# A change to a kernel

A Trainium2 kernel in Tile for eight cores. Each change is traced through the code before it is run; then its result is given, and at the end why.

## The inputs

From the reference program:

~~~python
kernel_name = 'mk_macaron_d1_jaxref_r4_947964'
~~~

The reference program's inputs, by name, type and shape, before any split over the cores:

~~~text
L0_attn_x: bfloat16 [1, 4096, 256]
L0_attn_w_q: bfloat16 [256, 256]
L0_attn_w_k: bfloat16 [256, 256]
L0_attn_w_v: bfloat16 [256, 256]
L0_attn_w_o: bfloat16 [256, 256]
L0_ffn_w_gate: bfloat16 [704, 256]
L0_ffn_w_up: bfloat16 [704, 256]
L0_ffn_w_down: bfloat16 [256, 704]
~~~

## The kernel

This version passes the check below.

~~~python
import numpy as np
import ml_dtypes
import concourse.bass as bass
from concourse import mybir
F32 = mybir.dt.float32
BF = mybir.dt.bfloat16
I16 = mybir.dt.int16
ACT = mybir.ActivationFunctionType
ALU = mybir.AluOpType
AX = mybir.AxisListType
RG = [list(range(8))]
T = 512
NT = 4
E = 256
NI = 704
A_Q = float(128.0 * np.log2(np.e) / 4.0)
LN2_128 = float(np.log(2.0) / 128.0)
U_GAP = float(72.0 * 128.0 * np.log2(np.e))
U_ROUND = 1.006
INV_MAX = 1e30
INV_MIN = 1e-37
I_OFF = float(127 * 128 - 75.017)
R_GROUP = 44
G_ON_DVE = 8
LAG_A, LAG_E, LAG_G = 3, 4, 8
N_L, N_B, N_M = 4, 13, 18
def input_shard_spec():
    m = ("core_a", "core_b", "hbm")
    return {
        "L0_attn_x": (None, m, None),
        "L0_ffn_w_gate": (m, None),
        "L0_ffn_w_up": (m, None),
        "L0_ffn_w_down": (m, None),
    }
def _tables():
    i = np.arange(8, dtype=np.float64)
    ang = (10000.0 ** (2.0 * i / 16.0)).astype(np.float32)
    th = (np.arange(4096, dtype=np.float32)[:, None] * ang[None, :]).astype(np.float32)
    cos = np.cos(th.astype(np.float64)).astype(np.float32).T
    sin = np.sin(th.astype(np.float64)).astype(np.float32).T
    C = np.zeros((128, 4096), np.float32)
    S = np.zeros((128, 4096), np.float32)
    for j in range(4):
        C[32 * j:32 * j + 8] = cos
        C[32 * j + 8:32 * j + 16] = cos
        C[32 * j + 16] = 1.0
        S[32 * j:32 * j + 8] = -sin
        S[32 * j + 8:32 * j + 16] = sin
    CS = np.stack([C, S], 1).reshape(128, 2, 8, 512).transpose(2, 0, 1, 3)
    return np.ascontiguousarray(CS)
def _consts():
    perm = np.zeros((128, 2, 2, 128), np.float32)
    for g2 in range(2):
        for j in range(4):
            for d in range(16):
                src = 2 * d if d < 8 else 2 * (d - 8) + 1
                base = (4 * g2 + j) * 16
                perm[base + src, 0, g2, 32 * j + d] = 1
                perm[base + (src ^ 1), 1, g2, 32 * j + d] = 1
    ident = np.eye(128, dtype=np.float32)
    sel = np.zeros((128, 128), np.float32)
    ones = np.zeros((128, 128), np.float32)
    for j in range(4):
        sel[32 * j:32 * j + 16, 32 * j + 16] = 1
        ones[32 * j + 16, 0] = 1
    return np.concatenate([perm.reshape(128, 512), ident, sel, ones], 1).astype(ml_dtypes.bfloat16)
def kernel(tc, ins, outs):
    nc = tc.nc
    x_in = ins["L0_attn_x"]
    out = outs[0]
    pid = nc.sync.partition_id()
    cs_dram = nc.inline_tensor(_tables(), name="rope_cs")
    const_dram = nc.inline_tensor(_consts(), name="sel_consts")
    from contextlib import ExitStack
    es = ExitStack()
    with es:
        P1 = es.enter_context(tc.sbuf_pool(name="persist", bufs=1))
        def tl(shape, dt, name):
            return P1.tile(shape, dt, name=name)
        xb = tl([128, NT, E], BF, "xb")
        x1 = tl([128, NT, E], F32, "x1")
        cst = tl([128, 896], BF, "cst")
        cs = tl([128, 2, T], F32, "cs")
        eps = tl([128, 1], F32, "eps")
        tiny = tl([128, 1], F32, "tiny")
        wall = tl([128, 8, 608], BF, "wall")
        wqT = tl([128, 2, 2, 2, 2, 128], BF, "wqT")
        wkT = tl([128, 2, 2, 2, 2, 128], BF, "wkT")
        wvT = tl([128, 2, E], BF, "wvT")
        woT = tl([128, 4, E], BF, "woT")
        kv = [tl([128, 8, 1026], BF, "kv%d" % g) for g in range(4)]
        kvo = tl([128, 4, 1026], BF, "kvo")
        qT = [tl([128, T], BF, "qT%d" % g) for g in range(4)]
        ysb = [tl([128, T], BF, "ysb%d" % g) for g in range(4)]
        km = tl([128, 4], F32, "km")
        rtall = tl([128, 4, 4, 4], F32, "rtall")
        perm = cst[:, 0:512]
        ident = cst[:, 512:640]
        sel = cst[:, 640:768]
        nc.sync.dma_start(out=xb[:], in_=x_in[0].rearrange("(t p) c -> p t c", p=128))
        wraw = tl([128, 688], BF, "wraw")
        nc.gpsimd.memset(wraw[64:128, 0:512], 0.0)
        nc.scalar.dma_start(out=wraw[0:88, 0:256], in_=ins["L0_ffn_w_gate"][:, :])
        nc.scalar.dma_start(out=wraw[0:88, 256:512], in_=ins["L0_ffn_w_up"][:, :])
        nc.scalar.dma_start(out=wraw[:, 512:688], in_=ins["L0_ffn_w_down"][:, :].rearrange("r (q c) -> (r q) c", q=4))
        nc.sync.dma_start(out=cst[:], in_=const_dram[:, :])
        wl = {}
        for n in ("q", "k", "v", "o"):
            wl[n] = tl([128, 2, E], BF, "wl_" + n)
            nc.sync.dma_start(out=wl[n][:], in_=ins["L0_attn_w_" + n][:, :].rearrange("(h p) c -> p h c", p=128))
        nc.sync.dma_start(out=cs[:], in_=cs_dram[bass.ds(pid, 1), :, :, :].rearrange("o p a c -> p (o a) c"))
        nc.vector.memset(eps[:], 1e-5)
        onecol = tl([128, 1], F32, "onecol")
        zw = tl([128, 32], BF, "zw")
        nc.gpsimd.memset(zw[:], 0.0)
        identf = tl([128, 128], F32, "identf")
        sel4 = tl([128, 4], F32, "sel4")
        nc.vector.tensor_copy(onecol[:], cst[:, 768:769])
        nc.vector.tensor_copy(identf[:], ident)
        nc.vector.tensor_copy(sel4[:], ident.rearrange("p (j d) -> p j d", d=32)[:, :, 16])
        nc.vector.memset(tiny[:], 1e-18)
        def quant(pool, src, dst, p, nb, tag, gp=True, srcf=None):
            n = nb * 16
            am = pool.tile([128, nb], F32, name=tag + "am")
            sc = pool.tile([128, nb], F32, name=tag + "sc")
            iv = pool.tile([128, nb], F32, name=tag + "iv")
            xn = pool.tile([128, nb, 16], F32, name=tag + "xn")
            pw = pool.tile([128, n], I16, name=tag + "pw")
            cm = pool.tile([128, nb, 16], BF, name=tag + "cm")
            tt = pool.tile([128, nb, 16], BF, name=tag + "tt")
            nc.vector.tensor_reduce(am[:p], src, AX.X, ALU.max, apply_absolute_value=True)
            nc.vector.tensor_scalar(sc[:p], am[:p], 1.0 / 6.0, 1e-12, ALU.mult, ALU.max)
            nc.vector.reciprocal(iv[:p], sc[:p])
            nc.vector.tensor_scalar(iv[:p], iv[:p], 1.0 - 1.2e-7, None, ALU.mult)
            e2 = nc.gpsimd if gp else nc.vector
            e2.tensor_tensor(xn[:p], src, iv[:p].unsqueeze(2).to_broadcast([p, nb, 16]), ALU.mult)
            hi = xn[:p].rearrange("p a b -> p (a b)").bitcast(I16).rearrange("p (n two) -> p n two", two=2)[:, :, 1]
            nc.vector.tensor_scalar(pw[:p], hi, 0x7F80, None, ALU.bitwise_and)
            cmf = cm[:p].rearrange("p a b -> p (a b)")
            nc.vector.tensor_scalar(cmf, pw[:p].bitcast(BF), 1.0, 96.0, ALU.max, ALU.mult)
            nc.vector.tensor_tensor(tt[:p], xn[:p], cm[:p], ALU.add)
            nc.vector.tensor_tensor(tt[:p], tt[:p], cm[:p], ALU.subtract)
            e2.tensor_tensor(dst, tt[:p], sc[:p].unsqueeze(2).to_broadcast([p, nb, 16]), ALU.mult)
        def layernorm(pool, src, dst, tiles, tag):
            n = len(tiles)
            st = pool.tile([128, n, 6], F32, name=tag + "st")
            mv = pool.tile([128, n, 2], F32, name=tag + "mv")
            rs = pool.tile([128, n], F32, name=tag + "rs")
            for i, t in enumerate(tiles):
                nc.vector.bn_stats(st[:, i, :], src[:, t, :])
                nc.vector.bn_aggr(mv[:, i, :], st[:, i, :])
            nc.scalar.activation(rs[:], mv[:, :, 1], ACT.Ln, bias=eps[:])
            last_act[0] = nc.scalar.activation(rs[:], rs[:], ACT.Exp, scale=-0.5)
            for i, t in enumerate(tiles):
                nc.vector.tensor_scalar(dst[:, i, :], src[:, t, :], mv[:, i, 0:1], rs[:, i:i + 1], ALU.subtract, ALU.mult)
        last_act = [None]
        preload = [True]
        def load_set(name):
            if not preload[0]:
                return
            if last_act[0] is None:
                nc.scalar.preload_act_table_set(name)
            else:
                with tc.issue_after(last_act[0].ins):
                    nc.scalar.preload_act_table_set(name)
        def ffn(pool, pp, src, tag, finish, before=None):
            xqT = pool.tile([128, NT, 2, 128], BF, name=tag + "xqT", bufs=1)
            for hf in range(2):
                tiles = (2 * hf, 2 * hf + 1)
                if before is not None:
                    for t in tiles:
                        before(t)
                xl = pool.tile([128, 2, 256], F32, name=tag + "xl")
                xq = pool.tile([128, 2, 256], BF, name=tag + "xq")
                layernorm(pool, src, xl, tiles, tag)
                quant(pool, xl[:].rearrange("p t (a b) -> p (t a) b", b=16), xq[:].rearrange("p t (a b) -> p (t a) b", b=16), 128, 32, tag + "q")
                tp = pp.tile([128, 2, 2, 128], BF, name="tp")
                for i in range(2):
                    for eh in range(2):
                        nc.tensor.transpose(tp[:, i, eh, :], xq[:, i, eh * 128:eh * 128 + 128], ident)
                nc.scalar.copy(xqT[:, 2 * hf:2 * hf + 2].rearrange("p t a b -> p (t a b)"), tp[:].rearrange("p t a b -> p (t a b)"))
            load_set("silu_and_others")
            for t in range(NT):
                h = pool.tile([128, 2, 352], F32, name=tag + "h")
                for hh in range(2):
                    pg = pp.tile([128, 352], F32, name="pg", bufs=2)
                    pu = pp.tile([128, 352], F32, name="pu", bufs=2)
                    for dst_, off in ((pg, 0), (pu, 176)):
                        for eh in range(2):
                            nc.tensor.matmul(dst_[:], xqT[:, t, eh, :],
                                             wall[:, 4 * hh:4 * hh + 4, off + 88 * eh:off + 88 * eh + 88],
                                             start=eh == 0, stop=eh == 1)
                    sg = pool.tile([128, 352], F32, name=tag + "sg")
                    last_act[0] = nc.scalar.activation(sg[:], pg[:], ACT.Silu)
                    nc.vector.tensor_tensor(h[:, hh, :], sg[:], pu[:], ALU.mult)
                hq = pool.tile([128, 44, 16], BF, name=tag + "hq")
                hT = pool.tile([88, 8, 128], BF, name=tag + "hT")
                quant(pool, h[:].rearrange("p a (b c) -> p (a b) c", c=16), hq[:], 128, 44, tag + "h")
                tp2 = pp.tile([128, 1024], BF, name="tp2", bufs=1)
                hqf = hq[:].rearrange("p a b -> p (a b)")
                for c in range(8):
                    nc.tensor.transpose(tp2[0:88, c * 128:c * 128 + 128], hqf[:, 88 * c:88 * c + 88], ident)
                nc.scalar.copy(hT[:].rearrange("p a b -> p (a b)"), tp2[0:88, :])
                py = pp.tile([128, 256], F32, name="py", bufs=1)
                for c in range(8):
                    q4, hf = c // 2, c % 2
                    o = 352 + hf * 128 + q4 * 32
                    nc.tensor.matmul(py[:], hT[:, c, :], wall[0:88, :, o:o + 32], start=c == 0, stop=c == 7)
                finish(t, py)
        with tc.sbuf_pool(name="wq_pool", bufs=1, reuse_waits="tile") as wp, tc.psum_pool(name="wq_ps", bufs=2, reuse_waits="tile") as pp:
            wqd = wp.tile([128, 43, 16], BF, name="wqd")
            wf = wp.tile([128, 43, 16], F32, name="wf")
            nc.vector.tensor_copy(wf[:].rearrange("p a b -> p (a b)"), wraw[:])
            quant(wp, wf[:], wqd[:], 128, 43, "w", gp=False)
            wf2 = wqd[:].rearrange("p a b -> p (a b)")
            wT = wp.tile([128, 608], BF, name="wT")
            tp = pp.tile([128, 1024], BF, name="tp")
            for c in range(4):
                nc.tensor.transpose(tp[:, c * 88:c * 88 + 88], wf2[0:88, c * 128:c * 128 + 128], ident[0:88, 0:88])
            for c in range(2):
                nc.tensor.transpose(tp[0:88, 512 + c * 128:640 + c * 128], wf2[:, 512 + 88 * c:600 + 88 * c], ident)
            nc.gpsimd.memset(wT[64:128, 352:608], 0.0)
            nc.scalar.copy(wT[:, 0:352], tp[:, 0:352])
            nc.scalar.copy(wT[0:88, 352:608].rearrange("p (h q r) -> p h q r", h=2, q=4),
                           tp[0:88, 512:768].rearrange("p (h r q) -> p h q r", h=2, q=4))
            with tc.collective(replica_groups=RG, shared_outs=[wall[:]], sems=1) as cc:
                (recv,) = cc.sems
                inc = cc.remote_dma_broadcast_einops(wall[:], wT[:], remote_sem=recv, repeat="R p f -> S p R f")
                cc.wait_inc(recv, inc, acquire=[wall[:]])
            for n, dst in (("k", wkT), ("q", wqT)):
                for eh in range(2):
                    for oh in range(2):
                        ps = pp.tile([128, 512], F32, name="wps")
                        nc.tensor.matmul(ps[:], wl[n][:, oh, eh * 128:eh * 128 + 128], perm, start=True, stop=True)
                        nc.scalar.copy(dst[:, eh, oh].rearrange("p a b c -> p (a b c)"), ps[:])
            for eh in range(2):
                ps = pp.tile([128, 512], F32, name="wps")
                for oh in range(2):
                    nc.tensor.matmul(ps[:, oh * 128:oh * 128 + 128], wl["v"][:, oh, eh * 128:eh * 128 + 128], ident, start=True, stop=True)
                nc.scalar.copy(wvT[:, eh, :], ps[:, 0:256])
            wop = wp.tile([128, 2, 16, 32], BF, name="wop")
            nc.gpsimd.memset(wop[:], 0.0)
            nc.gpsimd.tensor_copy(wop[:, :, :, 0:16], wl["o"][:].rearrange("p h (a b) -> p h a b", b=16))
            for oh in range(2):
                tp3 = pp.tile([128, 1024], BF, name="tp")
                for g in range(4):
                    nc.tensor.transpose(tp3[:, g * 128:g * 128 + 128], wop[:, oh, 4 * g:4 * g + 4, :].rearrange("p a b -> p (a b)"), ident)
                nc.scalar.copy(woT[:, :, oh * 128:oh * 128 + 128], tp3[:, 0:512].rearrange("p (g c) -> p g c", g=4))
        def fin1(t, py):
            nc.vector.scalar_tensor_tensor(x1[:, t, :], py[:], 0.5, xb[:, t, :], ALU.mult, ALU.add)
        load_set("natural_log_exp_and_others")
        with tc.sbuf_pool(name="f1", bufs=2, reuse_waits="tile") as fp, tc.psum_pool(name="f1p", bufs=1, reuse_waits="tile") as pp:
            ffn(fp, pp, xb, "f", fin1)
        mid = ExitStack()
        u2p = mid.enter_context(tc.sbuf_pool(name="u2p", bufs=2, reuse_waits="tile"))
        rq = [u2p.tile([128, T], F32, name="rq%d" % g, bufs=1) for g in range(4)]
        qn = [u2p.tile([128, T], F32, name="qn%d" % g, bufs=1) for g in range(4)]
        with tc.sbuf_pool(name="pr", bufs=2, reuse_waits="tile") as pr, tc.psum_pool(name="prp", bufs=2, reuse_waits="tile") as pp:
            xlT = pr.tile([128, 2, T], BF, name="xlT")
            nc.gpsimd.memset(kvo[:, :, 512:1024], 1.0)
            load_set("natural_log_exp_and_others")
            xla = pr.tile([128, NT, E], BF, name="xl2")
            for hf in range(2):
                layernorm(pr, x1, xla[:, 2 * hf:2 * hf + 2], (2 * hf, 2 * hf + 1), "p")
            for t in range(NT):
                xl = xla[:, t, :]
                tp = pp.tile([128, 256], BF, name="tp")
                for eh in range(2):
                    nc.tensor.transpose(tp[:, eh * 128:eh * 128 + 128], xl[:, eh * 128:eh * 128 + 128], ident)
                nc.scalar.copy(xlT[:, :, t * 128:t * 128 + 128], tp[:].rearrange("p (a b) -> p a b", a=2))
            def proj(w, g, scale, split):
                oh, g2 = g // 2, g % 2
                pa = pp.tile([128, T], F32, name="pa")
                pb = pp.tile([128, T], F32, name="pb")
                for ps, v in ((pa, 0), (pb, 1)):
                    for eh in range(2):
                        nc.tensor.matmul(ps[:], w[:, eh, oh, v, g2, :], xlT[:, eh, :], start=eh == 0, stop=eh == 1)
                r1 = pr.tile([128, T], F32, name="r1")
                r2 = pr.tile([128, T], F32, name="r2")
                nc.vector.scalar_tensor_tensor(r1[:], pa[:], scale, cs[:, 0, :], ALU.mult, ALU.mult)
                if split:
                    r0 = pr.tile([128, T], F32, name="r0")
                    nc.scalar.activation(r0[:], pb[:], ACT.Copy, scale=scale)
                    nc.gpsimd.tensor_tensor(r2[:], r0[:], cs[:, 1, :], ALU.mult)
                else:
                    nc.vector.scalar_tensor_tensor(r2[:], pb[:], scale, cs[:, 1, :], ALU.mult, ALU.mult)
                return r1, r2
            def norm_sq(src):
                sq = pr.tile([128, T], BF, name="sq")
                nc.scalar.activation(sq[:], src, ACT.Square)
                pn = pp.tile([128, T], F32, name="pn", bufs=2)
                nc.tensor.matmul(pn[:], sel, sq[:], start=True, stop=True)
                return pn
            def k_group(g):
                r1, r2 = proj(wkT, g, 1.0, g > 0)
                nc.vector.scalar_tensor_tensor(kvo[:, g, 0:512], r1[:], onecol[:], r2[:], ALU.add, ALU.add)
                pn = norm_sq(kvo[:, g, 0:512])
                nc.vector.tensor_reduce(kvo[:, g, 1024:1026].bitcast(F32), pn[:], AX.X, ALU.max)
            def q_group(g):
                r1, r2 = proj(wqT, g, A_Q, g > 0)
                nc.vector.tensor_tensor(rq[g][:], r1[:], r2[:], ALU.add)
                pn = norm_sq(rq[g][:])
                nc.scalar.activation(qn[g][:], pn[:], ACT.Ln, bias=tiny[:])
                nc.scalar.activation(qn[g][:], qn[g][:], ACT.Exp, scale=0.5)
            def send(cc, g):
                inc = cc.remote_dma_broadcast_einops(kv[g][:], kvo[:, g, :], remote_sem=cc.sems[g], repeat="R p f -> S p R f")
                cc.wait_inc(cc.sems[g], inc, acquire=[kv[g][:]])
            with tc.collective(replica_groups=RG, shared_outs=[kv[g][:] for g in range(4)], sems=4) as cc:
                k_group(0)
                for t in range(NT):
                    pv_ = pp.tile([128, T], F32, name="pb")
                    for eh in range(2):
                        nc.tensor.matmul(pv_[:, 0:256], xlT[:, eh, t * 128:t * 128 + 128], wvT[:, eh, :], start=eh == 0, stop=eh == 1)
                    dst = kvo[:, :, 512 + t * 128:640 + t * 128].rearrange("p g (j d) -> p g j d", d=32)[:, :, :, 0:16]
                    nc.scalar.copy(dst, pv_[:, 0:256].rearrange("p (g j d) -> p g j d", g=4, d=16))
                send(cc, 0)
                q_group(0)
                for g in range(1, 4):
                    k_group(g)
                    send(cc, g)
            for g in range(1, 4):
                q_group(g)
        def shift(g):
            k3 = tl([128, 3], F32, "k3_%d" % g)
            u2 = u2p.tile([128, T], F32, name="u2")
            nc.vector.tensor_reduce(km[:, g:g + 1], kv[g][:, :, 1024:1026].bitcast(F32).rearrange("p r o -> p (r o)"), AX.X, ALU.max)
            nc.scalar.activation(k3[:, 0:1], km[:, g:g + 1], ACT.Ln, bias=tiny[:])
            nc.scalar.activation(k3[:, 0:1], k3[:, 0:1], ACT.Exp, scale=0.5)
            nc.vector.tensor_scalar(k3[:, 1:2], k3[:, 0:1], -U_ROUND, None, ALU.mult)
            nc.vector.tensor_scalar(k3[:, 2:3], k3[:, 0:1], -0.5, None, ALU.mult)
            nc.vector.tensor_scalar(u2[:], qn[g][:], k3[:, 1:2], U_GAP, ALU.mult, ALU.add)
            nc.vector.scalar_tensor_tensor(u2[:], qn[g][:], k3[:, 2:3], u2[:], ALU.mult, ALU.min)
            nc.vector.tensor_tensor(qT[g][:], rq[g][:], u2[:], ALU.add)
        for g in range(4):
            shift(g)
        fl = lambda a: a.rearrange("p a b -> p (a b)")
        def exact_attention():
            with tc.sbuf_pool(name="ex", bufs=2) as ex:
                for g in range(4):
                    mx = ex.tile([128, NT, 4, 8], F32, name="mx")
                    sh = ex.tile([128, NT, 4, 32], F32, name="sh")
                    nc.gpsimd.memset(sh[:].rearrange("p a b c -> p (a b c)"), 0.0)
                    with tc.psum_pool(name="exp", bufs=2) as pp:
                        for t in range(NT):
                            for j in range(4):
                                for R in range(8):
                                    ps = pp.tile([128, T], F32, name="xs")
                                    nc.tensor.matmul(ps[:], qT[g][32 * j:32 * j + 32, t * 128:t * 128 + 128],
                                                     kv[g][32 * j:32 * j + 32, R, 0:512], start=True, stop=True, tile_position=(32 * j, 0))
                                    nc.vector.tensor_reduce(mx[:, t, j, R:R + 1], ps[:], AX.X, ALU.max)
                            nc.vector.tensor_reduce(sh[:, t, :, 16], mx[:, t], AX.X, ALU.max, negate=True)
                        shp = pp.tile([128, T], F32, name="shp", bufs=1)
                        for t in range(NT):
                            nc.tensor.matmul(shp[:, t * 128:t * 128 + 128], sh[:, t].rearrange("p a b -> p (a b)"), identf[:], start=True, stop=True)
                        q2 = ex.tile([128, T], BF, name="q2")
                        nc.vector.tensor_tensor(q2[:], qT[g][:], shp[:], ALU.add)
                    with tc.psum_pool(name="exp2", bufs=2) as pp:
                        pv = pp.tile([128, T], F32, name="pv", bufs=1)
                        for kb in range(32):
                            R, t = kb // 4, kb % 4
                            for jp in range(2):
                                s2 = pp.tile([128, 2, T], F32, name="s2")
                                p = ex.tile([128, 2, T], BF, name="p")
                                for jj in range(2):
                                    j = 2 * jp + jj
                                    nc.tensor.matmul(s2[:, jj, :], kv[g][32 * j:32 * j + 32, R, t * 128:t * 128 + 128],
                                                     q2[32 * j:32 * j + 32, :], start=True, stop=True, tile_position=(32 * j, 0))
                                nc.scalar.activation(fl(p[:]), fl(s2[:]), ACT.Exp, scale=LN2_128)
                                for jj in range(2):
                                    j = 2 * jp + jj
                                    nc.tensor.matmul(pv[32 * j:32 * j + 32, :], kv[g][:, R, 512 + t * 128 + 32 * j:544 + t * 128 + 32 * j],
                                                     p[:, jj, :], start=kb == 0, stop=kb == 31, tile_position=(0, 32 * j))
                        yu = ex.tile([128, T], F32, name="yu")
                        nc.scalar.copy(yu[:], pv[:])
                        lt = pp.tile([128, 4, 4], F32, name="lt", bufs=1)
                        for t in range(NT):
                            nc.tensor.matmul(lt[:, t, :], yu[:, t * 128:t * 128 + 128], sel4[:], start=True, stop=True)
                        rt = ex.tile([128, 16], F32, name="rt")
                        nc.vector.reciprocal(rt[:], fl(lt[:]))
                        rb = ex.tile([128, 4, 128], F32, name="rb")
                        nc.vector.tensor_copy(rb[:].rearrange("p a (b c) -> p (a b) c", c=32), rt[:].unsqueeze(2).to_broadcast([128, 16, 32]))
                        bc = pp.tile([128, T], F32, name="bc", bufs=1)
                        for t in range(NT):
                            nc.tensor.matmul(bc[:, t * 128:t * 128 + 128], rb[:, t], identf[:], start=True, stop=True)
                        nc.vector.tensor_tensor(ysb[g][:], yu[:], bc[:], ALU.mult)
        with tc.sbuf_pool(name="at", bufs=1, reuse_waits="tile") as at, tc.psum_pool(name="atp", bufs=1, reuse_waits="tile") as pp, \
                tc.manual_schedule(engines={mybir.EngineType.PE}):
            pvt, nterm, done = {}, {}, {}
            norm_state = {}
            def pv_round(items):
                for g, kb, j, rhs in items:
                    if g not in pvt:
                        pvt[g] = pp.tile([128, T], F32, name="pv", bufs=2)
                    R, t = kb // 4, kb % 4
                    c = done.get((g, j), 0)
                    done[(g, j)] = c + 1
                    nc.tensor.matmul(pvt[g][32 * j:32 * j + 32, :], kv[g][:, R, 512 + t * 128 + 32 * j:544 + t * 128 + 32 * j], rhs,
                                     start=c == 0, stop=c + 1 == nterm[(g, j)], tile_position=(0, 32 * j))
            nt = {}
            def norm_step(g, st, r, last):
                n = r - st[0]
                steps = {}
                if last:
                    steps = {0: [("y", 0), ("l", range(4)), ("b", range(4)), ("m", 0)]}
                else:
                    steps = {0: [("y", 0)], N_M: [("m", 0)]}
                    for t in range(NT):
                        steps[N_L + t] = [("l", [t])]
                        steps.setdefault(N_B + t, []).append(("b", [t]))
                for what, ts in steps.get(n, []):
                    if what == "y":
                        yu = nt["y"] = at.tile([128, T], F32, name="yu", bufs=2)
                        nc.scalar.copy(yu[:], pvt[g][:])
                    elif what == "l":
                        yu = nt["y"]
                        if 0 in ts:
                            nt["l"] = pp.tile([128, 4, 4], F32, name="pv", bufs=2)
                        for t in ts:
                            nc.tensor.matmul(nt["l"][:, t, :], yu[:, t * 128:t * 128 + 128], sel4[:], start=True, stop=True)
                        if 3 in ts:
                            rt = rtall[:, g].rearrange("p a b -> p (a b)")
                            nc.vector.reciprocal(rt, nt["l"][:].rearrange("p a b -> p (a b)"))
                            rb = nt["r"] = at.tile([128, 4, 4, 32], F32, name="rb", bufs=1)
                            (nc.vector if last else nc.gpsimd).tensor_copy(rb[:].rearrange("p a b c -> p (a b) c"), rt.unsqueeze(2).to_broadcast([128, 16, 32]))
                    elif what == "b":
                        if 0 in ts:
                            nt["b"] = pp.tile([128, T], F32, name="pv", bufs=2)
                        for t in ts:
                            nc.tensor.matmul(nt["b"][:, t * 128:t * 128 + 128], nt["r"][:, t].rearrange("p b c -> p (b c)"), identf[:], start=True, stop=True)
                    else:
                        nc.vector.tensor_tensor(ysb[g][:], nt["y"][:], nt["b"][:], ALU.mult)
                        st[1] = 3
            rounds = []
            for g in range(4):
                nxt = [0, 0]
                for i in range(R_GROUP):
                    a = (0, 1, 1, 0)[i % 4]
                    units = [(nxt[a], a, False)]
                    nxt[a] += 1
                    if i % 2 and i < R_GROUP - 4:
                        units.append((nxt[1 - a], 1 - a, True))
                        nxt[1 - a] += 1
                    rounds.append((g, units))
                    for _, jp, is_d in units:
                        for jj in range(2):
                            k_ = (g, 2 * jp + jj)
                            nterm[k_] = nterm.get(k_, 0) + (2 if is_d else 1)
                assert nxt == [32, 32]
            ready = [[], []]
            ng = 0
            nr = len(rounds)
            r = 0
            while r < nr or any(ready) or not (len(norm_state) == 4 and all(st[1] == 3 for st in norm_state.values())):
                if r < nr:
                    g, units = rounds[r]
                    tiles = []
                    for kb, jp, is_d in units:
                        tiles.append(pp.tile([128, 2, T], F32, name="sd" if is_d else "sa", bufs=1 if is_d else 2))
                    for (kb, jp, is_d), st_ in zip(units, tiles):
                        R, t = kb // 4, kb % 4
                        for jj in range(2):
                            j = 2 * jp + jj
                            nc.tensor.matmul(st_[:, jj, :], kv[g][32 * j:32 * j + 32, R, t * 128:t * 128 + 128],
                                             qT[g][32 * j:32 * j + 32, :], start=True, stop=True, tile_position=(32 * j, 0))
                    for (kb, jp, is_d), st_ in zip(units, tiles):
                        if is_d:
                            ii = at.tile([128, 2, T], I16, name="ii", bufs=4)
                            pe = at.tile([128, 2, T], I16, name="pe", bufs=6)
                            pf = at.tile([128, 2, T], I16, name="pf", bufs=3)
                            pg = at.tile([128, 2, T], BF, name="pg", bufs=8)
                            nc.vector.tensor_scalar(fl(ii[:]), fl(st_[:]), I_OFF, 0.0, ALU.add, ALU.max)
                            nc.vector.tensor_scalar(fl(pf[:]), fl(ii[:]), 0x7F, 0x3F00, ALU.bitwise_and, ALU.bitwise_or)
                            nc.vector.tensor_scalar(fl(pe[:]), fl(ii[:]), 0x7F80, None, ALU.bitwise_and)
                            ng += 1
                            eng = nc.vector if ng % G_ON_DVE == 0 else nc.gpsimd
                            eng.tensor_tensor(fl(pg[:]), fl(ii[:]).bitcast(BF), fl(pf[:]).bitcast(BF), ALU.mult)
                            ready[jp].append((r + LAG_E, [(g, kb, 2 * jp + jj, pe[:, jj, :].bitcast(BF)) for jj in range(2)]))
                            ready[jp].append((r + LAG_G, [(g, kb, 2 * jp + jj, pg[:, jj, :]) for jj in range(2)]))
                        else:
                            p = at.tile([128, 2, T], BF, name="p", bufs=8)
                            nc.scalar.activation(fl(p[:]), fl(st_[:]), ACT.Exp, scale=LN2_128)
                            ready[jp].append((r + LAG_A, [(g, kb, 2 * jp + jj, p[:, jj, :]) for jj in range(2)]))
                for q_ in ready:
                    q_.sort(key=lambda e: e[0])
                while True:
                    ok = [bool(q_) and q_[0][0] <= r for q_ in ready]
                    late = any(q_ and q_[0][0] + 2 <= r for q_ in ready)
                    if not (all(ok) or late):
                        break
                    pv_round([it for q_, o in zip(ready, ok) if o for it in q_.pop(0)[1]])
                for g in range(4):
                    if r < nr and r % 4 and 0 < done.get((g, 0), 0) < nterm[(g, 0)]:
                        nc.tensor.matmul(pvt[g][0:32, 0:256], zw[:], qT[g][:, 0:256], start=False, stop=False,
                                         tile_position=(0, 0), skip_group_check=True)
                        break
                for g in range(4):
                    if all(done.get((g, j), 0) == nterm[(g, j)] for j in range(4)):
                        norm_step(g, norm_state.setdefault(g, [r, 0]), r, g == 3)
                r += 1
        mid.close()
        def post(first):
            with tc.sbuf_pool(name="f2", bufs=2, reuse_waits="tile") as fp, tc.psum_pool(name="f2p", bufs=1, reuse_waits="tile") as pp:
                x2 = fp.tile([128, NT, E], F32, name="x2", bufs=1)
                W = [E + 2 if t == 0 else E for t in range(NT)]
                obs = [fp.tile([128, W[t]], BF, name="ob%d" % t, bufs=1) for t in range(NT)]
                evs = [fp.tile([128, 8, W[t]], BF, name="ev%d" % t, bufs=1) for t in range(NT)]
                mm = fp.tile([128, 2], F32, name="mm", bufs=1)
                ra = rtall[:].rearrange("p a b c -> p (a b c)")
                def bad_rows(dst):
                    nc.vector.tensor_reduce(mm[:, 0:1], ra, AX.X, ALU.max)
                    nc.vector.tensor_reduce(mm[:, 1:2], ra, AX.X, ALU.min)
                    nc.vector.tensor_scalar(mm[:, 1:2], mm[:, 1:2], INV_MIN, None, ALU.is_lt)
                    nc.vector.scalar_tensor_tensor(dst, mm[:, 0:1], INV_MAX, mm[:, 1:2], ALU.is_gt, ALU.add)
                def fin2(t, py):
                    ob, ev = obs[t], evs[t]
                    if t == 0:
                        bad_rows(ob[:, E:E + 2].bitcast(F32))
                    nc.vector.scalar_tensor_tensor(ob[:, 0:E], py[:], 0.5, x2[:, t, :], ALU.mult, ALU.add)
                    inc = cc.remote_dma_broadcast_einops(ev[:], ob[:], remote_sem=cc.sems[t], repeat="R p f -> S p R f")
                    cc.wait_inc(cc.sems[t], inc, acquire=[ev[:]])
                    nc.sync.dma_start(out=out[0].rearrange("(r t p) c -> t p r c", r=8, t=4)[t], in_=ev[:, :, 0:E])
                    if t == 0 and first:
                        mt = pp.tile([1, 128], F32, name="mt", bufs=1)
                        m3 = fp.tile([128, 1], F32, name="m3", bufs=1)
                        nc.vector.tensor_reduce(m3[:], ev[:, :, E:E + 2].bitcast(F32).rearrange("p r o -> p (r o)"), AX.X, ALU.max)
                        nc.tensor.matmul(mt[:], m3[:], identf[:], start=True, stop=True)
                        nc.vector.tensor_reduce(flag[:], mt[:], AX.X, ALU.max)
                def oproj(t):
                    po = pp.tile([128, 256], F32, name="py", bufs=1)
                    for g in range(4):
                        nc.tensor.matmul(po[:], ysb[g][:, t * 128:t * 128 + 128], woT[:, g, :], start=g == 0, stop=g == 3)
                    nc.vector.tensor_tensor(x2[:, t, :], po[:], x1[:, t, :], ALU.add)
                with tc.collective(replica_groups=RG, shared_outs=[ev[:] for ev in evs], sems=4) as cc:
                    ffn(fp, pp, x2, "f", fin2, before=oproj)
        flag = tl([1, 1], mybir.dt.int32, "flag")
        post(True)
        preload[0] = False
        fv = nc.values_load(flag[0:1, 0:1], min_val=0, max_val=2)
        with tc.If(fv > 0):
            exact_attention()
            post(False)
~~~

## The check

Each version is built for the chip and then run in the instruction-level simulator with its race detector on. The run must end, and the outputs must be finite and agree with the reference within bounds. A version can fail by a data race, a semaphore race, a deadlock, NaN or inf, wrong values, a read of memory that it has not written, or a refusal by the build. The simulator fills memory that was never written with NaN and refuses most reads of bytes that still belong to an earlier tile. Tile gives a tile its slot at its first write; tiles of one tag take their slots in the order in which the code first writes them, while other ready work may be reordered; a deadlock over slots is found when the kernel is built.

## Change 1, to the kernel above

~~~diff
--- before.py
+++ after.py
@@ -111,7 +111,7 @@
         nc.sync.dma_start(out=cs[:], in_=cs_dram[bass.ds(pid, 1), :, :, :].rearrange("o p a c -> p (o a) c"))
         nc.vector.memset(eps[:], 1e-5)
         onecol = tl([128, 1], F32, "onecol")
-        zw = tl([128, 32], BF, "zw")
+        zw = tl([128, 128], BF, "zw")
         nc.gpsimd.memset(zw[:], 0.0)
         identf = tl([128, 128], F32, "identf")
         sel4 = tl([128, 4], F32, "sel4")
@@ -437,7 +437,7 @@
                     a = (0, 1, 1, 0)[i % 4]
                     units = [(nxt[a], a, False)]
                     nxt[a] += 1
-                    if i % 2 and i < R_GROUP - 4:
+                    if i % 2 and i not in ((R_GROUP - 3, R_GROUP - 1) if g == 3 else (13, 31)):
                         units.append((nxt[1 - a], 1 - a, True))
                         nxt[1 - a] += 1
                     rounds.append((g, units))
@@ -462,6 +462,10 @@
                             j = 2 * jp + jj
                             nc.tensor.matmul(st_[:, jj, :], kv[g][32 * j:32 * j + 32, R, t * 128:t * 128 + 128],
                                              qT[g][32 * j:32 * j + 32, :], start=True, stop=True, tile_position=(32 * j, 0))
+                    if len(units) == 1 and all(0 < done.get((g, j), 0) < nterm[(g, j)] for j in range(4)):
+                        o = 64 * (1 - units[0][1])
+                        nc.tensor.matmul(pvt[g][:], zw[o:o + 64, :], qT[g][o:o + 64, :], start=False, stop=False,
+                                         tile_position=(o, 0), skip_group_check=True)
                     for (kb, jp, is_d), st_ in zip(units, tiles):
                         if is_d:
                             ii = at.tile([128, 2, T], I16, name="ii", bufs=4)
@@ -488,11 +492,6 @@
                     if not (all(ok) or late):
                         break
                     pv_round([it for q_, o in zip(ready, ok) if o for it in q_.pop(0)[1]])
-                for g in range(4):
-                    if r < nr and r % 4 and 0 < done.get((g, 0), 0) < nterm[(g, 0)]:
-                        nc.tensor.matmul(pvt[g][0:32, 0:256], zw[:], qT[g][:, 0:256], start=False, stop=False,
-                                         tile_position=(0, 0), skip_group_check=True)
-                        break
                 for g in range(4):
                     if all(done.get((g, j), 0) == nterm[(g, j)] for j in range(4)):
                         norm_step(g, norm_state.setdefault(g, [r, 0]), r, g == 3)
~~~

### Trace

1. The diff, hunk by hunk.
 - `zw` grows from `[128, 32]` to `[128, 128]` bf16, 64 to 256 bytes per partition, in the persist pool. The memset is the same line.
 - The double-unit rule changes. Groups 0 to 2 now skip `i` = 13 and 31, and group 3 skips 41 and 43. This touches tags `sd`, `ii`, `pe`, `pf`, `pg`, `nterm` and the `ready` queues.
 - A new matmul is added in single-unit rounds, after the scores. It reads `zw[o:o+64, :]` and `qT[g][o:o+64, :]`, writes all of `pvt[g]`, and has `tile_position=(o, 0)`.
 - The old filler into `pvt[g][0:32, 0:256]` is removed.

2. Space. Large persist tiles: kv 65664, wall 9728, kvo 8208, wqT and wkT 8192, qT and ysb 8192, x1 and cs 8192, wl 4096, xb and woT 4096, cst 1792, wraw 1376, wvT 1024, identf 512, rtall 256. These make 121328 bytes, and the small tiles with the new `zw` add about 600. `u2p` holds 16384 + 4096 = 20480. `at` holds yu 4096, rb 2048, ii 8192, pe 12288, pf 6144, pg 16384, p 16384 = 65536. The sum is near 207950 of about 212,800 bytes. The growth of 192 bytes fits.

3. Does the assertion `nxt == [32, 32]` still hold? The pattern `(0, 1, 1, 0)` gives 22 single picks to each side over 44 rounds. The odd rounds are 22; `i % 4 == 1` adds to side 0 and `i % 4 == 3` to side 1, 11 each. Skipping 13 and 31 removes one from each, and skipping 41 and 43 does the same. 22 + 10 = 32 on both sides. `nterm` is filled from the same list, so starts and stops match.

4. Initialised operands. `nc.gpsimd.memset(zw[:], 0.0)` covers all 128 columns. `qT[g]` is written in full by `shift(g)`. Rows outside a head's used dimensions are finite. The product is exactly zero.

5. Accumulation bits. The new matmul has `start=False` and writes four quadrants by 512 columns. Its guard is `all(0 < done.get((g, j), 0) < nterm[(g, j)] for j in range(4))`, so each quadrant already had a `start=True` matmul of 512 columns. By the Trainium skill's PSUM page, the bits are then set there and a matmul without the first flag adds. A sum of zero changes nothing. The upper bound keeps the filler off a closed group, and `g` comes from `rounds[r]`, so the key exists in `pvt` whenever the guard is true.

6. Do later double units in groups 0 to 2 break the `pv` slots? The last one is at `i` = 43, so its `pg` terms are due at relative round 51, while the next group's first terms are due at 47. From 47 to about 52 both `pvt[g]` and `pvt[g+1]` are open, in the tag's two slots. `norm_step` begins after `pvt[g]` is complete: the copy `y` frees its slot, `l` comes four rounds later, `b` at 13 takes the slot of `l` after the reciprocal, and `m` reads at 18. That is about relative round 70, and `pvt[g+2]` is first written near 91. Two slots serve the order.

7. The SBUF slots of `at`. A double unit comes at most every second round. `pg` is consumed at lag 8, at most about two rounds late, so about six are live of eight. `pe` at lag 4 has at most four live of six. `p` at lag 3 has about six of eight. Each reuse of `pg`, `pe` and `p` waits for a PE read earlier in the PE order, so no cycle forms there.

8. Legality of the new matmul. Both operands start at partition `o`, 0 or 64, K is 64, M is 128 and N is 512 fp32, which is one bank. Operands are bf16 in SBUF and the output is fp32 PSUM. `tile_position` row equals the operands' start partition and column 0 equals the output's start. This meets the tile-position rule.

9. PSUM conflict inside PE. The tensor-engine notes let matmuls of distinct row groups overlap, and the Trainium skill's PSUM page warns that different row tiles must not write one bank together. The scores of a single unit on side `jp` use rows 64·jp to 64·jp+63 and write `sa` banks. The filler uses the other 64 rows and writes the `pv` bank. The banks differ, so overlap is harmless.

10. Filler against the `pv` terms. Those read `kv[g][:, R, ...]`, K of 128 with `tile_position=(0, 32 * j)`. They occupy every row group, the filler's included, so they cannot run beside it in disjoint rows. They sit in PE order and share rows in both directions.

11. Filler against filler of the other half. Opposite halves in consecutive rounds occur at 12/13 and 30/31 in groups 0 to 2, and at 40/41 and 42/43 in group 3. Running the queues: at round 12 the carried side-0 entry pairs with the unit of 9, so a `pv` pair is issued. After the gap at 13 the lead passes to side 1, and round 30 also issues a pair. Round 40 issues one. At round 42 side 1 is empty and side 0's head was due at 41, not yet late, so nothing is issued.

12. So 42 (`o` = 0) and 43 (`o` = 64) have only round 43's scores between them. That round has `a` = 0, so its scores use rows 0 to 63, the rows of filler 42. They must follow it in those rows, and filler 43 follows them in order. The page states that matmuls start and complete in program order. The second filler begins streaming only after a matmul that waited for the first, so the two writes do not meet. A detector that demands a stricter relation between unequal row tiles would object; that residue stays.

13. The removed block carried no wait; manual PE order and Tile's dependencies remain. ScalarE's copy of `pvt` is ordered after all PE writes by tile tracking.

14. Forecast: no fault is established. The riskiest access is the 64-row filler into the live `pv` bank; it is closed by the full-row `pv` matmuls and, at 42/43, by scores on the shared rows.

Verdict before the run: it passes the check (chance of passing: 69 in 100).

### Result

The version failed with a data race.

~~~text
concourse.bass_interp.WorkerRaceCondition: Worker process crashed during simulation: 1 (exit code 1), 2 (exit code 1), 3 (exit code 1), 4 (exit code 1), 5 (exit code 1), 6 (exit code 1), 8 (exit code 1)
Worker 1 raised bass_rust.PsumBankConflict: PSUM bank conflict (core 0): PE WRITE(pv_883) and the earlier PE WRITE(pv_883) both use PSUM bank 6, partitions 0-31, and nothing orders them: the earlier instruction is PE instruction #430 and engine PE is only synchronized with PE instructions through #428. PSUM collision: two Tensor Engine matmuls from different row tiles (stationary operands at SBUF partitions 0 and 64, tiling mode 64x128) write the same PSUM bank quadrant (partitions 0-127 and 0-127) without ordering. The PE array runs different row tiles of one tiling mode concurrently; on trn2 [cut]
Prior Instruction I-911 :  PE Matmult out=[dt.float32@pv_883_set:[[512, 128], [1, 512]]] in=[dt.bfloat16@qT0_115_set:[[512, 64], [1, 512]], dt.bfloat16@zw_143_set:[[128, 64], [1, 128]]] start_tensor_calc=False stop_tensor_calc=False tile_size=(64, 128) tile_position=(0, 0) ldweights=False  layer=timed_kernel
Current Instruction I-937 :  PE Matmult out=[dt.float32@pv_883_set:[[512, 128], [1, 512]]] in=[dt.bfloat16@qT0_115_set+32768:[[512, 64], [1, 512]], dt.bfloat16@zw_143_set+8192:[[128, 64], [1, 128]]] start_tensor_calc=False stop_tensor_calc=False tile_size=(64, 128) tile_position=(64, 0) ldweights=False  layer=timed_kernel
Prior Instruction Traceback:
File "kernel.py", line 467, in kernel
nc.tensor.matmul(pvt[g][:], zw[o:o + 64, :], qT[g][o:o + 64, :], start=False, stop=False,
Current Instruction Traceback:
File "kernel.py", line 467, in tile_own_86b5
~~~

## Trying a fix

The message names two fillers into `pv_883`, bank 6: I-911 (PE #430) with operands at partition 0, I-937 at partition 64, both 64x128 tiles writing partitions 0-127; synchronization reaches only #428. The text after "on trn2" is cut. `o = 64 * (1 - units[0][1])` alternates the halves. In group 0, the guard first holds at round 6 (side 1, `o` = 0); round 8 (side 0) takes `o` = 64, likely this pair. Round 7 issues full-row `pv` terms between them, but these supply no completion wait on the filler, so step 10's closure fails. The same slip recurs at every alternation, 30/31 and 42/43 included. A repair can give all fillers one row tile. Using all 128 rows at `(0, 0)` does so and still drives the half that the scores leave idle.

~~~diff
--- before.py
+++ after.py
@@ -464,7 +464,6 @@
                                              qT[g][32 * j:32 * j + 32, :], start=True, stop=True, tile_position=(32 * j, 0))
                     if len(units) == 1 and all(0 < done.get((g, j), 0) < nterm[(g, j)] for j in range(4)):
-                        o = 64 * (1 - units[0][1])
-                        nc.tensor.matmul(pvt[g][:], zw[o:o + 64, :], qT[g][o:o + 64, :], start=False, stop=False,
-                                         tile_position=(o, 0), skip_group_check=True)
+                        nc.tensor.matmul(pvt[g][:], zw[:], qT[g][:], start=False, stop=False,
+                                         tile_position=(0, 0), skip_group_check=True)
                     for (kb, jp, is_d), st_ in zip(units, tiles):
                         if is_d:
~~~

Every filler becomes a 128x128 matmul at row 0, and the `pv` terms also span all rows from row 0, so no two writers of the bank come from different row tiles. `zw` is zero and `qT` finite on all 128 partitions, and the guard already covers four quadrants, so values stay. No space is added. The remaining risk is the moved double units at 41 and 43, whose late terms stretch slot lifetimes; the counts leave room. Chance of passing: 86 in 100.

The patched version passed the check.

The run confirms that fillers sharing one row tile pass, together with the moved double units; no run tested those alone, and the patched version was not run on a chip. The patch cures the fault, since writers of the `pv` bank now all start at row 0 and span 128 rows. It gives up the half-row form: the filler shares rows with its round's scores and cannot run beside them. No other printed line needs mending.

## Why change 1 failed

The rule that decides the case is in the message and on the Trainium skill's PSUM page: different row tiles of one tiling mode may not write one PSUM bank at the same time, and software must order them. Queue order among TensorE instructions does not supply that order, and Tile adds none beyond it for two TensorE accesses to one bank of one tile.

Before the change, the filler used all 128 rows at `tile_position=(0, 0)`, as the `pv` terms use all rows. The bank therefore had no writers from two row tiles.

Harm on a chip is unclear for the failing version (not run): the full-row matmuls in between may separate the reported writes, but none stands between the fillers of rounds 42 and 43 of group 3.

The trace in hindsight. Step 11 listed too little: "Opposite halves in consecutive rounds occur at 12/13 and 30/31". It looked only at adjacent rounds, although fillers also follow each other across a double round. Listing `o` over rounds 6, 8, 10, 12 gives 0, 64, 0, 64, so nearly every successive pair has opposite halves.

Steps 11 and 14, resting on step 10, took an intervening full-row `pv` matmul as ordering between two row tiles. The checker did not accept it. Step 12 used program order where its own sentence proved only when streaming begins, then set aside the "stricter relation" that decided the run. Step 9 named the right rule but applied it only to scores, whose banks differ.

The recount agrees with step 11 that round 12 issues a pair and round 42 issues none. Its reason for round 42 is false, though: side 1 is not empty there, since the double units of 35 and 39 left entries due at 43, and nothing is issued because that head is not yet due. Steps 3 and 5 hold, and the patched version keeps the double-unit rule and the guard that they examined.

To carry over. When matmuls that use fewer than 128 rows write the same PSUM bank and quadrant, list the row position of every successive write there. Do not count program order or matmuls in between as the ordering that different row tiles need.
